# A change to a kernel

A Trainium2 kernel in Tile for eight cores. Each change is traced through the code before it is run; then its result is given, and at the end why.

## The inputs

From the reference program:

~~~python
kernel_name = 'mk_macaron_d1_jaxref_r2_dce682'
~~~

The reference program's inputs, by name, type and shape, before any split over the cores:

~~~text
L0_attn_x: bfloat16 [2, 2048, 2048]
L0_attn_A_log: bfloat16 [2048, 16]
L0_attn_D: bfloat16 [2048]
L0_attn_x_proj_w: bfloat16 [96, 2048]
L0_attn_dt_proj_w: bfloat16 [2048, 64]
L0_attn_dt_proj_b: bfloat16 [2048]
L0_ffn_W_res: bfloat16 [16, 2048]
L0_ffn_W_pre: bfloat16 [4, 2048]
L0_ffn_W_post: bfloat16 [4, 2048]
L0_ffn_H_res_base: bfloat16 [4, 4]
L0_ffn_H_pre_base: bfloat16 [4]
L0_ffn_H_post_base: bfloat16 [4]
L0_ffn_gate: bfloat16 [1]
L0_ffn_W_branch: bfloat16 [512, 512]
~~~

## The kernel

This version passes the check below.

~~~python
from concourse import mybir
import concourse.bass as bass
from concourse.masks import make_identity
from concourse.libnrt import PhysicalAddress
from concourse.replica_groups import logical_to_physical_core_id
from concourse.kernels.custom_comms.operand import get_peer_info
ALU = mybir.AluOpType
AF = mybir.ActivationFunctionType
AX = mybir.AxisListType
bf = mybir.dt.bfloat16
f32 = mybir.dt.float32
GROUPS = [list(range(8))]
NCH = 4
TC = 512
EPS_LN = 1e-5
EPS_RMS = 1.1920929e-07
def input_shard_spec():
    q = ("core_b", "hbm")
    return {
        "L0_attn_A_log": (q, None),
        "L0_attn_D": (q,),
        "L0_attn_dt_proj_w": (q, None),
        "L0_attn_dt_proj_b": (q,),
    }
def kernel(tc, ins, outs):
    nc = tc.nc
    out = outs[0]
    x = ins["L0_attn_x"]
    pid = nc.sync.partition_id()
    from contextlib import ExitStack
    with ExitStack() as st:
        cst = st.enter_context(tc.sbuf_pool(name="cst", bufs=1))
        P1 = st.enter_context(tc.sbuf_pool(name="p1", bufs=1))
        P2 = st.enter_context(tc.sbuf_pool(name="p2", bufs=2))
        SM = st.enter_context(tc.sbuf_pool(name="sm", bufs=8))
        AT = st.enter_context(ExitStack())
        PA = AT.enter_context(tc.sbuf_pool(name="pa", bufs=1))
        PA2 = AT.enter_context(tc.sbuf_pool(name="pa2", bufs=2))
        PB = st.enter_context(tc.psum_pool(name="pb", bufs=2))
        PY = st.enter_context(tc.psum_pool(name="py", bufs=1))
        PM = st.enter_context(tc.psum_pool(name="pm", bufs=2))
        nc.scalar.preload_act_table_set("natural_log_exp_and_others")
        X = []
        for c in range(NCH):
            t = P1.tile([128, 2048], bf, name=f"x{c}")
            for b in range(2):
                nc.sync.dma_start(out=t[b * 64:(b + 1) * 64, :], in_=x[b, bass.ds(pid * 64 + c * TC, 64), :])
            X.append(t)
        idt = cst.tile([128, 128], bf, name="idt")
        make_identity(nc, idt[:])
        eps_ln = cst.tile([128, 1], f32, name="epsln")
        nc.vector.memset(eps_ln[:], EPS_LN)
        eps_rms = cst.tile([128, 1], f32, name="epsrms")
        nc.vector.memset(eps_rms[:], EPS_RMS)
        gate = cst.tile([128, 1], bf, name="gate")
        nc.scalar.dma_start(out=gate[:], in_=ins["L0_ffn_gate"][:].partition_broadcast(128))
        base = cst.tile([128, 24], bf, name="base")
        nc.scalar.dma_start(out=base[:, 0:16], in_=ins["L0_ffn_H_res_base"][:, :].flatten().partition_broadcast(128))
        nc.scalar.dma_start(out=base[:, 16:20], in_=ins["L0_ffn_H_pre_base"][:].partition_broadcast(128))
        nc.scalar.dma_start(out=base[:, 20:24], in_=ins["L0_ffn_H_post_base"][:].partition_broadcast(128))
        wcat = PA.tile([24, 2048], bf, name="wcat", tag="h", bufs=6)
        nc.scalar.dma_start(out=wcat[0:16, :], in_=ins["L0_ffn_W_res"][:, :])
        nc.scalar.dma_start(out=wcat[16:20, :], in_=ins["L0_ffn_W_pre"][:, :])
        nc.scalar.dma_start(out=wcat[20:24, :], in_=ins["L0_ffn_W_post"][:, :])
        xpw = PA.tile([96, 2048], bf, name="xpw", tag="h", bufs=6)
        nc.scalar.dma_start(out=xpw[:], in_=ins["L0_attn_x_proj_w"][:, :])
        wb = cst.tile([128, 4, 512], bf, name="wb")
        nc.scalar.dma_start(out=wb[:], in_=ins["L0_ffn_W_branch"][:, :].rearrange("(k p) n -> p k n", p=128))
        dtw = cst.tile([128, 4, 64], bf, name="dtw")
        nc.scalar.dma_start(out=dtw[:], in_=ins["L0_attn_dt_proj_w"][:, :].rearrange("(j p) r -> p j r", p=128))
        alog = cst.tile([128, 4, 16], bf, name="alog")
        nc.scalar.dma_start(out=alog[:], in_=ins["L0_attn_A_log"][:, :].rearrange("(j p) n -> p j n", p=128))
        dtb_b = cst.tile([128, 4], bf, name="dtb_b")
        nc.scalar.dma_start(out=dtb_b[:], in_=ins["L0_attn_dt_proj_b"][:].rearrange("(j p) -> p j", p=128))
        dsk_b = cst.tile([128, 4], bf, name="dsk_b")
        nc.scalar.dma_start(out=dsk_b[:], in_=ins["L0_attn_D"][:].rearrange("(j p) -> p j", p=128))
        gh = cst.tile([128, 1], f32, name="gh")
        gp = cst.tile([128, 1], f32, name="gp")
        gm = cst.tile([128, 1], f32, name="gm")
        nc.scalar.activation(gp[:], gate[:], AF.Abs)
        nc.scalar.activation(gp[:], gp[:], AF.Exp, scale=-1.0)
        nc.vector.tensor_scalar(gp[:], gp[:], 1.0, None, ALU.add)
        nc.vector.reciprocal(gp[:], gp[:])
        nc.vector.tensor_scalar(gm[:], gate[:], 0.0, None, ALU.is_ge)
        nc.vector.tensor_scalar(gh[:], gm[:], 1.0, -0.5, ALU.mult, ALU.add)
        nc.vector.tensor_scalar(gp[:], gp[:], -0.5, None, ALU.add)
        nc.vector.tensor_tensor(gh[:], gh[:], gp[:], ALU.mult)
        nc.vector.tensor_scalar(gh[:], gh[:], 0.25, None, ALU.add)
        g1 = cst.tile([128, 1], f32, name="g1")
        nc.vector.tensor_scalar(g1[:], gh[:], -1.0, 0.5, ALU.mult, ALU.add)
        eye = cst.tile([128, 16], f32, name="eye")
        nc.vector.memset(eye[:], 0.0)
        for i in range(4):
            nc.vector.tensor_copy(eye[:, i * 5:i * 5 + 1], g1[:])
        wT = cst.tile([128, 16, 24], bf, name="wT")
        xpT = cst.tile([128, 16, 96], bf, name="xpwT")
        dwT = cst.tile([64, 4, 128], bf, name="dwT")
        for k0 in range(0, 16, 8):
            ps = PM.tile([128, 8, 128], bf, name="pm")
            for k in range(8):
                nc.tensor.transpose(ps[:, k, 0:24], wcat[:, (k0 + k) * 128:(k0 + k + 1) * 128], idt[0:24, 0:24])
            nc.vector.tensor_copy(wT[:, k0:k0 + 8, :], ps[:, :, 0:24])
        diagD = cst.tile([128, 4, 128], bf, name="diagD")
        Aneg = cst.tile([128, 4, 16], f32, name="Aneg")
        def diag(dst, src, n):
            nc.gpsimd.affine_select(dst, src.unsqueeze(2).broadcast_to([128, n, 128]), pattern=[[0, n], [-1, 128]],
                                    compare_op=ALU.is_equal, fill=0.0, base=0, channel_multiplier=1)
        def setup_attn():
            for k0 in range(0, 16, 8):
                ps = PM.tile([128, 8, 128], bf, name="pm")
                for k in range(8):
                    nc.tensor.transpose(ps[:, k, 0:96], xpw[:, (k0 + k) * 128:(k0 + k + 1) * 128], idt[0:96, 0:96])
                nc.scalar.copy(xpT[:, k0:k0 + 8, :], ps[:, :, 0:96])
            ps = PM.tile([128, 8, 128], bf, name="pm")
            for j in range(4):
                nc.tensor.transpose(ps[0:64, j, :], dtw[:, j, :], idt[:])
            nc.scalar.copy(dwT[:], ps[0:64, 0:4, :])
            diag(diagD[:], dsk_b[:], 4)
            nc.scalar.activation(Aneg[:].rearrange("p a b -> p (a b)"), alog[:].rearrange("p a b -> p (a b)"), AF.Exp)
            nc.gpsimd.tensor_scalar(Aneg[:], Aneg[:], -1.0, None, ALU.mult)
        def layernorm(xt, xn, r2, mid):
            bs = SM.tile([128, 4, 6], f32, name="bs")
            for k in range(4):
                nc.vector.bn_stats(bs[:, k, :], xt[:, k * 512:(k + 1) * 512])
                if mid:
                    yield
            mv = SM.tile([128, 2], f32, name="mv")
            nc.vector.bn_aggr(mv[:], bs[:].rearrange("p a b -> p (a b)"))
            lv = SM.tile([128, 1], f32, name="lv")
            rs = SM.tile([128, 1], f32, name="rs")
            nm = SM.tile([128, 1], f32, name="nm")
            if mid:
                yield
            nc.scalar.activation(lv[:], mv[:, 1:2], AF.Ln, bias=eps_ln[:])
            nc.scalar.activation(rs[:], lv[:], AF.Exp, scale=-0.5)
            if r2 is not None:
                w = SM.tile([128, 1], f32, name="w")
                nc.scalar.activation(w[:], lv[:], AF.Exp, scale=-1.0)
                nc.scalar.activation(w[:], mv[:, 1:2], AF.Ln, bias=eps_rms[:], scale=w[:])
                nc.scalar.activation(r2[:], w[:], AF.Exp, scale=-0.5)
            if mid:
                yield
            nc.vector.tensor_scalar(nm[:], mv[:, 0:1], rs[:], -1.0, ALU.mult, ALU.mult)
            if mid:
                yield
                nc.scalar.activation(xn[:], xt[:], AF.Identity, bias=nm[:], scale=rs[:])
            else:
                nc.vector.tensor_scalar(xn[:, 0:1024], xt[:, 0:1024], mv[:, 0:1], rs[:], ALU.subtract, ALU.mult)
                nc.scalar.activation(xn[:, 1024:2048], xt[:, 1024:2048], AF.Identity, bias=nm[:], scale=rs[:])
        def transpose_half(xn, h):
            ps = PM.tile([128, 8, 128], bf, name="pm")
            for k in range(8):
                nc.tensor.transpose(ps[:, k, :], xn[:, (h * 8 + k) * 128:(h * 8 + k + 1) * 128], idt[:])
            return ps
        def ffn_pre(xt, xn, Z, i, mid=False):
            r2 = SM.tile([128, 1], f32, name="r2")
            yield from layernorm(xt, xn, r2, mid)
            yield from wait(3)
            xT = PA.tile([128, 16, 128], bf, name="xT")
            for h in range(2):
                ps = transpose_half(xn, h)
                yield
                (nc.scalar.copy if h or mid else nc.vector.tensor_copy)(xT[:, h * 8:(h + 1) * 8, :], ps[:])
                yield
            lg = PM.tile([128, 24], f32, name="pm")
            for k in range(16):
                nc.tensor.matmul(lg[:], xT[:, k, :], wT[:, k, :], start=(k == 0), stop=(k == 15))
            yield
            nc.vector.scalar_tensor_tensor(Z[:, i, :], lg[:], r2[:], base[:], ALU.mult, ALU.add)
            yield
        def bc(ap, n):
            return ap.unsqueeze(2).broadcast_to([ap.shape[0], ap.shape[1], n])
        def rowv(t, T):
            return t[:].rearrange("p a (i j) -> p (a i) j", j=4)
        def colv(t, T):
            return t[:].rearrange("p a (i j) -> p a j i", j=4)
        def chain(Z, coefR, coefP, T, tag):
            v = nc.vector
            G = T * 4
            L = P1.tile([128, T, 16], f32, name=f"L{tag}")
            W = P1.tile([128, T, 16], f32, name=f"W{tag}")
            r = P1.tile([128, G], f32, name=f"r{tag}")
            cc = P1.tile([128, G], f32, name=f"c{tag}")
            s = P1.tile([128, G], f32, name=f"s{tag}")
            Sx = P1.tile([128, T, 8], f32, name=f"Sx{tag}")
            sm = P1.tile([128, T * 2], f32, name=f"smx{tag}")
            Sg = Sx[:].rearrange("p a (b n) -> p a b n", n=4)
            smb = sm[:].rearrange("p (a b) -> p a b", b=2)
            smB = smb.unsqueeze(3).broadcast_to([128, T, 2, 4])
            Zs = Z[:, :, 16:24].rearrange("p a (b n) -> p a b n", n=4)
            v.tensor_scalar(L[:], Z[:, :, 0:16], 10.0, None, ALU.mult)
            v.tensor_reduce(smb, Zs, AX.X, ALU.max)
            yield
            v.tensor_reduce(s[:], rowv(L, T), AX.X, ALU.max)
            v.tensor_tensor(Sg, Zs, smB, ALU.subtract)
            yield
            v.tensor_tensor(rowv(L, T), rowv(L, T), bc(s[:], 4), ALU.subtract)
            nc.scalar.activation(Sx[:], Sx[:], AF.Exp)
            yield
            nc.scalar.activation(W[:], L[:], AF.Exp)
            v.tensor_reduce(smb, Sg, AX.X, ALU.add)
            yield
            v.tensor_reduce(s[:], rowv(W, T), AX.X, ALU.add)
            v.reciprocal(sm[:], sm[:])
            yield
            nc.scalar.activation(s[:], s[:], AF.Ln)
            v.tensor_tensor(Sg, Sg, smB, ALU.mult)
            yield
            v.tensor_tensor(rowv(L, T), rowv(L, T), bc(s[:], 4), ALU.subtract)
            v.tensor_scalar(coefP[:, :, 0:4], Sx[:, :, 0:4], 1.0, None, ALU.mult)
            v.tensor_scalar(coefP[:, :, 4:8], Sx[:, :, 4:8], 0.5, None, ALU.mult)
            yield
            s4 = s[:].rearrange("p (a j) -> p a j", j=4)
            cb = cc[:].rearrange("p (a j) -> p a j", j=4)
            rb = r[:].rearrange("p (a j) -> p a j", j=4)
            def bcol(t3):
                return t3.unsqueeze(2).broadcast_to([128, T, 4, 4])
            def brow(t3):
                return t3.unsqueeze(2).broadcast_to([128, T, 4, 4])
            def m4(t):
                return t[:].rearrange("p a (i j) -> p a i j", j=4)
            v.tensor_reduce(s4, colv(L, T), AX.X, ALU.max)
            yield
            v.tensor_tensor(m4(L), m4(L), bcol(s4), ALU.subtract)
            yield
            nc.scalar.activation(W[:], L[:], AF.Exp)
            yield
            v.tensor_reduce(s4, colv(W, T), AX.X, ALU.add)
            yield
            nc.scalar.activation(s[:], s[:], AF.Ln)
            yield
            v.tensor_tensor(m4(L), m4(L), bcol(s4), ALU.subtract)
            yield
            FL = -42.0
            A = P1.tile([128, T, 16], f32, name=f"A{tag}")
            Lc = P1.tile([128, T, 16], f32, name=f"Lc{tag}")
            G = P1.tile([128, T, 16], f32, name=f"G{tag}")
            RR = P1.tile([128, T, 16], f32, name=f"RR{tag}")
            CR = P1.tile([128, T, 16], f32, name=f"CR{tag}")
            CE = P1.tile([128, T, 16], f32, name=f"CE{tag}")
            RE = P1.tile([128, T, 16], f32, name=f"RE{tag}")
            def fl(t):
                return t[:].rearrange("p a k -> p (a k)")
            def swap(t):
                return t[:].rearrange("p a (j i) -> p a i j", i=4)
            v.memset(RR[:], 0.0)
            v.memset(CR[:], 0.0)
            for it in range(49):
                if it == 0 or it == 25:
                    if it:
                        nc.scalar.activation(rb, m4(RE)[:, :, 0, :], AF.Ln)
                        nc.scalar.activation(cb, m4(CE)[:, :, 0, :], AF.Ln)
                        yield
                        v.tensor_tensor(rb, rb, m4(Lc)[:, :, :, 3], ALU.subtract)
                        v.tensor_tensor(cb, cb, m4(A)[:, :, 3, :], ALU.subtract)
                        yield
                        v.tensor_tensor(rowv(L, T), rowv(L, T), bc(r[:], 4), ALU.add)
                        yield
                        v.tensor_tensor(m4(L), m4(L), bcol(cb), ALU.add)
                        yield
                    v.tensor_scalar(Lc[:], L[:], FL, None, ALU.max)
                    yield
                    v.tensor_tensor(m4(A), m4(Lc), m4(Lc)[:, :, :, 3:4].broadcast_to([128, T, 4, 4]), ALU.subtract)
                    yield
                    v.tensor_tensor(m4(G), m4(A), m4(A)[:, :, 3:4, :].broadcast_to([128, T, 4, 4]), ALU.subtract)
                    nc.scalar.activation(m4(CE), m4(A)[:, :, 3:4, :].broadcast_to([128, T, 4, 4]), AF.Exp)
                    yield
                    v.tensor_tensor(m4(RR)[:, :, :, 1:4], m4(G)[:, :, :, 0:3], m4(G)[:, :, :, 1:4], ALU.subtract)
                    v.tensor_tensor(swap(CR)[:, :, 1:4, :], m4(G)[:, :, 0:3, :], m4(G)[:, :, 1:4, :], ALU.subtract)
                    yield
                    nc.scalar.activation(m4(RR)[:, :, :, 1:4], m4(RR)[:, :, :, 1:4], AF.Exp)
                    nc.scalar.activation(m4(CR)[:, :, :, 1:4], m4(CR)[:, :, :, 1:4], AF.Exp)
                    yield
                v.tensor_tensor_scan(fl(W), fl(RR), fl(CE), 0.0, ALU.mult, ALU.add)
                yield
                v.reciprocal(m4(RE), m4(W)[:, :, :, 3].unsqueeze(2).broadcast_to([128, T, 4, 4]))
                yield
                v.tensor_tensor_scan(fl(W), fl(CR), fl(RE), 0.0, ALU.mult, ALU.add)
                yield
                v.reciprocal(m4(CE), m4(W)[:, :, :, 3].unsqueeze(2).broadcast_to([128, T, 4, 4]))
                yield
            nc.scalar.activation(G[:], G[:], AF.Exp)
            v.tensor_tensor(m4(W), swap(RE), m4(CE), ALU.mult)
            yield
            v.tensor_tensor(W[:], W[:], G[:], ALU.mult)
            yield
            for a in range(T):
                v.scalar_tensor_tensor(coefR[:, a, :], W[:, a, :], gh[:], eye[:], ALU.mult, ALU.add)
            yield
        def together(*gens):
            gens = list(gens)
            while gens:
                for g in list(gens):
                    if next(g, gens) is gens:
                        gens.remove(g)
        YBR = {}
        def ffn_branch(k, xn, cp):
            dpre = P1.tile([128, 4, 128], bf, name="dpre")
            diag(dpre[:], cp[:, 0:4], 4)
            dpost = P1.tile([128, 4, 128], bf, name=f"dpost{k[1]}")
            diag(dpost[:], cp[:, 4:8], 4)
            pp = PM.tile([128, 4, 128], f32, name="pm")
            for cb in range(4):
                for n in range(4):
                    nc.tensor.matmul(pp[:, cb, :], xn[:, n * 512 + cb * 128:n * 512 + (cb + 1) * 128], dpre[:, n, :],
                                     start=(n == 0), stop=(n == 3))
            xp = P1.tile([128, 4, 128], bf, name="xpre")
            nc.scalar.copy(xp[:], pp[:])
            py = PM.tile([128, 512], f32, name="pm")
            for cb in range(4):
                nc.tensor.matmul(py[:], xp[:, cb, :], wb[:, cb, :], start=(cb == 0), stop=(cb == 3))
            y = P1.tile([128, 512], bf, name=f"ybr{k[1]}")
            nc.scalar.copy(y[:], py[:])
            YBR[k] = (dpost, y)
        def wait(n):
            for _ in range(n):
                yield
        def ffn_mix(k, xt, xn, cr, xo):
            dpost, y = YBR[k]
            dgr = []
            for s in range(4):
                d = P2.tile([128, 4, 128], bf, name="dgr", bufs=4)
                diag(d[:], cr[:, s * 4:s * 4 + 4], 4)
                dgr.append(d)
            yield from wait(5)
            for s in range(4):
                po = PM.tile([128, 512], f32, name="pm")
                nc.tensor.matmul(po[:], idt[:], xt[:, s * 512:(s + 1) * 512], start=True, stop=False)
                nc.tensor.matmul(po[:], dpost[:, s, :], y[:], start=False, stop=False)
                for j in range(4):
                    nc.tensor.matmul(po[:], dgr[s][:, j, :], xn[:, j * 512:(j + 1) * 512], start=False, stop=(j == 3))
                yield
                nc.scalar.copy(xo[:, s * 512:(s + 1) * 512], po[:])
                yield
        ASRC = [PA.tile([128, 8, 5, 64], bf, name=f"asrc{i}") for i in range(2)]
        for i in range(2):
            nc.gpsimd.memset(ASRC[i][96:128, :, 4, :], 0.0)
        REC, YSRC, YDST = [None] * NCH, [None] * NCH, [None] * NCH
        def attn_send(c, x1, mid):
            xn = XN[c]
            yield from layernorm(x1, xn, None, mid)
            yield from wait(3)
            src = ASRC[c % 2]
            for h in range(2):
                ps = transpose_half(xn, h)
                yield
                for b in range(2):
                    (nc.scalar.copy if b or mid else nc.vector.tensor_copy)(
                        src[:, b * 4 + h * 2:b * 4 + h * 2 + 2, 0:4, :],
                        ps[:].rearrange("p (q j) (b t) -> p q j b t", j=4, b=2)[:, :, :, b, :])
                yield
            px = PM.tile([96, 2, 64], f32, name="pm")
            for k in range(16):
                q, j = k // 4, k % 4
                nc.tensor.matmul(px[:], xpT[:, k, :],
                                 src[:].rearrange("p (b q) j t -> p b q j t", b=2)[:, :, q, j, :], start=(k == 0), stop=(k == 15))
            yield
            for b in range(2):
                (nc.scalar.copy if b or mid else nc.vector.tensor_copy)(
                    src[0:96, b * 4:b * 4 + 4, 4, :], px[:, b, :].unsqueeze(1).broadcast_to([96, 4, 64]))
            yield
            rec = PA2.tile([128, 8, 5, 64], bf, name="arec")
            with tc.collective(replica_groups=GROUPS, shared_outs=[rec[:]], sems=1) as cc:
                (sem,) = cc.sems
                inc = cc.remote_dma_broadcast_einops(
                    rec[:].rearrange("p r j t -> p r (j t)"), src[:].rearrange("p r j t -> p r (j t)"),
                    remote_sem=sem, rearrange="R p S f -> S p R f")
                cc.wait_inc(sem, inc, acquire=[rec[:]])
            REC[c] = rec
            yield
        carry = cst.tile([128, 4, 16], bf, name="carry")
        CUR, PREP = {}, [None] * NCH
        GDONE = [0] * NCH
        def refill(c, g, Bt, cd):
            cb = PA.tile([128, 4, TC], bf, name=f"Cb{g}")
            nc.sync.dma_start(out=cb[:].rearrange("p n t -> p (n t)"),
                              in_=cd[4 * g:4 * g + 4, :].flatten().partition_broadcast(128))
            d = PA.tile([128, 4, 4, 128], bf, name=f"dgB{g}")
            diag(d[:].rearrange("p a n t -> p (a n) t"), Bt[:, g, :], 16)
            CUR[c, g] = (cb, d)
        def prep(c):
            rec = REC[c]
            v = nc.vector if c == 0 else nc.gpsimd
            cd = nc.dram_tensor(f"cd{c}", [16, TC], bf)
            nc.sync.dma_start(out=cd[:, :].rearrange("n (r t) -> n r t", r=8), in_=rec[80:96, :, 4, :])
            Bt = PA2.tile([128, 4, 16], bf, name="Bt")
            pt = PM.tile([128, 4, 96], bf, name="pm")
            for tb in range(4):
                for u in range(2):
                    nc.tensor.transpose(pt[u * 64:(u + 1) * 64, tb, :], rec[0:96, 2 * tb + u, 4, :], idt[0:96, 0:96])
            yield
            nc.scalar.copy(Bt[:].rearrange("p g (b n) -> p g b n", n=4), pt[:, :, 64:80].rearrange("p b (g n) -> p g b n", n=4))
            yield
            dtxs = []
            def part_a(j):
                dt = PA.tile([128, TC], f32, name="dt", bufs=8)
                dtx = PA2.tile([128, TC], bf, name="dtx", bufs=4)
                pd = PM.tile([128, TC], f32, name="pm")
                nc.tensor.matmul(pd[:], dwT[:, j, :], rec[0:64, :, 4, :], start=True, stop=True)
                yield
                az = PA.tile([128, TC], f32, name="az")
                rz = PA.tile([128, TC], f32, name="rz")
                nc.scalar.activation(az[:], pd[:], AF.Abs, bias=dtb[:, j:j + 1])
                nc.scalar.activation(rz[:], pd[:], AF.Relu, bias=dtb[:, j:j + 1])
                if c:
                    yield
                nc.scalar.activation(az[:], az[:], AF.Exp, scale=-1.0)
                nc.scalar.activation(az[:], az[:], AF.Ln, bias=1.0)
                v.tensor_tensor(dt[:], az[:], rz[:], ALU.add)
                v.tensor_tensor(dtx[:].rearrange("p (r t) -> p r t", r=8), dt[:].rearrange("p (r t) -> p r t", r=8),
                                rec[:, :, j, :], ALU.mult)
                if c == 0 and j == 0:
                    refill(c, 0, Bt, cd)
                dtxs.append((dt, dtx))
                yield
            def part_b(j):
                dt, dtx = dtxs[j]
                dtxT = PA2.tile([128, 4, 128], bf, name="dtxT", bufs=8)
                pt = PM.tile([128, 4, 128], bf, name="pm")
                for tb in range(4):
                    nc.tensor.transpose(pt[:, tb, :], dtx[:, tb * 128:(tb + 1) * 128], idt[:])
                yield
                nc.scalar.copy(dtxT[:], pt[:])
                DT[c, j] = (dt, dtxT)
                yield
            if c == 0:
                for j in range(4):
                    yield from part_a(j)
                    yield from part_b(j)
            else:
                for j in range(4):
                    yield from part_a(j)
                yield from wait(3)
                for j in range(4):
                    yield
                    yield from part_b(j)
            for g in range(1 if c == 0 else 0, 4):
                while c and GDONE[c - 1] <= g:
                    yield
                refill(c, g, Bt, cd)
                yield
        DT, PYT, PEND = {}, {}, []
        items = [(c, g, j) for c in range(NCH) for g in range(4) for j in range(4)]
        def flush():
            c, g, j, h = PEND.pop(0)
            if g == 0:
                PYT[c, j] = PY.tile([128, TC], f32, name=f"py{j}")
                nc.tensor.matmul(PYT[c, j][:], diagD[:, j, :], REC[c][:, :, j, :], start=True, stop=False)
            y = PYT[c, j]
            for m in range(4):
                nc.tensor.matmul(y[:], idt[:], h[:, m, :], start=False, stop=(g == 3 and m == 3))
            if g < 3:
                return
            if j == 0:
                YSRC[c] = PA2.tile([128, 8, 4, 64], bf, name="ysrc")
            nc.scalar.copy(YSRC[c][:, :, j, :], y[:].rearrange("p (r t) -> p r t", r=8))
            if j < 3:
                return
            ysrc = YSRC[c]
            ydst = PA.tile([128, 8, 4, 64], bf, name="ydst")
            with tc.collective(replica_groups=GROUPS, shared_outs=[ydst[:]], sems=1) as cc:
                (sem,) = cc.sems
                inc = cc.remote_dma_broadcast_einops(
                    ydst[:].rearrange("p r j t -> p r (j t)"), ysrc[:].rearrange("p r j t -> p r (j t)"),
                    remote_sem=sem, rearrange="R p S f -> S p R f")
                cc.wait_inc(sem, inc, acquire=[ydst[:]])
            YDST[c] = ydst
        def attention(c, pump):
            def need(d, k):
                for _ in range(200):
                    if k in d:
                        return d[k]
                    pump()
                assert False, k
            AQ = {}
            def expo(i):
                _, g, j = items[i // 4]
                dt, _ = need(DT, (c, j))
                a = PA.tile([128, TC], f32, name="a", bufs=9)
                nc.scalar.activation(a[:], dt[:], AF.Exp, scale=Aneg[:, j, g * 4 + i % 4:g * 4 + i % 4 + 1])
                AQ[i] = a
            nxt = i0 = c * 64
            for it in range(c * 16, c * 16 + 16):
                _, g, j = items[it]
                Cb, dgB = need(CUR, (c, g))
                _, dtxT = need(DT, (c, j))
                h = PA.tile([128, 4, TC], bf, name="h", bufs=6)
                for m in range(4):
                    n = g * 4 + m
                    ahead = it * 4 + m + (6 if c or it >= 4 else 2)
                    while nxt <= min(ahead, i0 + 63):
                        expo(nxt)
                        nxt += 1
                    a = AQ.pop(it * 4 + m)
                    pb = PB.tile([128, TC], f32, name="pb")
                    for tb in range(4):
                        nc.tensor.matmul(pb[:, tb * 128:(tb + 1) * 128], dtxT[:, tb, :], dgB[:, tb, m, :], start=True, stop=True)
                    nc.vector.tensor_tensor_scan(h[:, m, :], a[:], pb[:],
                                                 0.0 if c == 0 else carry[:, j, n:n + 1], ALU.mult, ALU.add)
                    pump()
                v = nc.vector if j == 3 and g >= 2 else nc.gpsimd
                if c < NCH - 1:
                    v.tensor_copy(carry[:, j, g * 4:g * 4 + 4], h[:, :, TC - 1])
                v.tensor_tensor(h[:], h[:], Cb[:], ALU.mult)
                PEND.append((c, g, j, h))
                if len(PEND) > 3:
                    flush()
                if j == 3:
                    GDONE[c] = g + 1
        def add_y(c, xt):
            while YDST[c] is None:
                yield
            if c < NCH - 1:
                yield from wait(10)
            ydst = YDST[c]
            v5 = ydst[:].rearrange("p (b q) j t -> p b q j t", b=2)
            for h in range(2):
                ps = PM.tile([128, 8, 128], bf, name="pm")
                for k in range(8):
                    q, j = (h * 8 + k) // 4, k % 4
                    for b in range(2):
                        nc.tensor.transpose(ps[b * 64:(b + 1) * 64, k, :], v5[:, b, q, j, :], idt[:])
                yield
                nc.vector.tensor_tensor(xt[:, h * 1024:(h + 1) * 1024], xt[:, h * 1024:(h + 1) * 1024],
                                        ps[:].rearrange("p k t -> p (k t)"), ALU.add)
                yield
        dtb = cst.tile([128, 4], f32, name="dtb")
        nc.vector.tensor_copy(dtb[:], dtb_b[:])
        def seq(*gens):
            for g in gens:
                yield from g() if callable(g) else g
        def run(gen):
            for _ in gen:
                pass
        XN = [P1.tile([128, 2048], bf, name=f"xn{c}") for c in range(NCH)]
        GRP = [(0, [0]), (1, [1, 2, 3])]
        def chain_tiles(tag, T):
            return (P1.tile([128, T, 24], f32, name=f"Z{tag}"), P1.tile([128, T, 16], f32, name=f"cR{tag}"),
                    P1.tile([128, T, 8], f32, name=f"cP{tag}"))
        ZA, ZB = chain_tiles("a", 1), chain_tiles("b", 3)
        run(ffn_pre(X[0], XN[0], ZA[0], 0))
        together(seq(chain(*ZA, 1, "s1")),
                 seq(*[ffn_pre(X[c], XN[c], ZB[0], c - 1, True) for c in range(1, 4)], chain(*ZB, 3, "s3")))
        setup_attn()
        zi = [(ZA, 0)] + [(ZB, c - 1) for c in range(1, NCH)]
        for c, (z, i) in enumerate(zi):
            ffn_branch((1, c), XN[c], z[2][:, i, :])
        def tok1(c):
            z, i = zi[c]
            yield from ffn_mix((1, c), X[c], XN[c], z[1][:, i, :], X[c])
            yield from attn_send(c, X[c], c > 0)
        run(tok1(0))
        Z2A, Z2B = chain_tiles("c", 3), chain_tiles("d", 1)
        def tok2(c):
            yield from add_y(c, X[c])
            yield from ffn_pre(X[c], XN[c], Z2A[0] if c < 3 else Z2B[0], c if c < 3 else 0, c < 3)
        def preps():
            for c in range(NCH):
                while REC[c] is None:
                    yield
                if c:
                    yield from wait(8)
                yield from prep(c)
        streams = [preps(), seq(tok1(1), tok1(2), tok1(3), tok2(0), tok2(1), tok2(2))]
        def pump():
            for s in streams:
                next(s, None)
        with tc.manual_schedule(engines={mybir.EngineType.PE, mybir.EngineType.Activation, mybir.EngineType.Pool,
                                         mybir.EngineType.DVE}):
            for c in range(NCH):
                attention(c, pump)
        while PEND:
            flush()
        for s in streams:
            run(s)
        def lag(n, gen):
            for _ in range(n):
                yield
            yield from gen
        together(chain(*Z2A, 3, "s3"), lag(40, seq(tok2(3), chain(*Z2B, 1, "s1"))))
        AT.close()
        with tc.sbuf_pool(name="po", bufs=1, reuse_waits="tile") as PO:
            og = [PO.tile([128, 8, 2048], bf, name=f"og{c}") for c in range(NCH)]
            with tc.collective(replica_groups=GROUPS, shared_outs=[o[:] for o in og], sems=NCH) as cc:
                for c in range(NCH):
                    z, i = (Z2A, c) if c < 3 else (Z2B, 0)
                    ffn_branch((2, c), XN[c], z[2][:, i, :])
                    run(ffn_mix((2, c), X[c], XN[c], z[1][:, i, :], X[c]))
                for c in range(NCH):
                    for arm in tc.SwitchCoreId([mybir.EngineType.Pool]):
                        r = arm.logical % 8
                        root = PhysicalAddress.from_phys(
                            logical_to_physical_core_id(arm.logical - r, arm.node_id_4), node_id=arm.node_id_4)
                        peer = get_peer_info(arm.pa, root)
                        cc.remote_dma(og[c][:, r, :], X[c][:], remote_sem=cc.sems[c], pid=peer.peer_pid,
                                      routing_id=peer.peer_routing_id, dma_engine_mask=peer.peer_dma_mask)
                        if r == 0:
                            srcs = [PhysicalAddress.from_phys(logical_to_physical_core_id(arm.logical + k, arm.node_id_4),
                                                              node_id=arm.node_id_4) for k in range(8)]
                            cc.wait_inc(cc.sems[c], sum(bin(get_peer_info(s, root).peer_dma_mask).count("1") for s in srcs),
                                        acquire=[og[c][:]])
                    with tc.If(pid == 0):
                        for b in range(2):
                            nc.sync.dma_start(
                                out=out[b, c * TC:(c + 1) * TC, :].rearrange("(r t) d -> t r d", r=8),
                                in_=og[c][b * 64:(b + 1) * 64, :, :])
~~~

## The check

Each version is built for the chip and then run in the instruction-level simulator with its race detector on. The run must end, and the outputs must be finite and agree with the reference within bounds. A version can fail by a data race, a semaphore race, a deadlock, NaN or inf, wrong values, a read of memory that it has not written, or a refusal by the build. The simulator fills memory that was never written with NaN and refuses most reads of bytes that still belong to an earlier tile. Tile gives a tile its slot at its first write; tiles of one tag take their slots in the order in which the code first writes them, while other ready work may be reordered; a deadlock over slots is found when the kernel is built. The race detector takes semaphore waits and drains, with what follows from them, as order. Queue order serves between TensorE's matmuls and transposes, except in the row-tile case below; on another engine it does not order a compute instruction's write after an earlier compute instruction's read, whatever the distance. It also counts as data races, when nothing orders them, two engines on one PSUM bank and 32-partition quadrant, reads included; two matmuls from different row tiles of one tiling mode into one bank and quadrant; and two Pool instructions in which different Q7 cores both read or both write the same 16 partitions, the cores being counted from each operand's start partition. A wait on an engine's compute instruction covers its earlier compute instructions. Most reads of SBUF or PSUM bytes last written under another tensor's name are refused, padding included.

## Change 1, to the kernel above

~~~diff
--- before.py
+++ after.py
@@ -32,7 +32,7 @@
         cst = st.enter_context(tc.sbuf_pool(name="cst", bufs=1))
         P1 = st.enter_context(tc.sbuf_pool(name="p1", bufs=1))
         P2 = st.enter_context(tc.sbuf_pool(name="p2", bufs=2))
-        SM = st.enter_context(tc.sbuf_pool(name="sm", bufs=8))
+        SM = st.enter_context(tc.sbuf_pool(name="sm", bufs=6))
         AT = st.enter_context(ExitStack())
         PA = AT.enter_context(tc.sbuf_pool(name="pa", bufs=1))
         PA2 = AT.enter_context(tc.sbuf_pool(name="pa2", bufs=2))
@@ -118,43 +118,54 @@
             diag(diagD[:], dsk_b[:], 4)
             nc.scalar.activation(Aneg[:].rearrange("p a b -> p (a b)"), alog[:].rearrange("p a b -> p (a b)"), AF.Exp)
             nc.gpsimd.tensor_scalar(Aneg[:], Aneg[:], -1.0, None, ALU.mult)
-        def layernorm(xt, xn, r2, mid):
-            bs = SM.tile([128, 4, 6], f32, name="bs")
-            for k in range(4):
-                nc.vector.bn_stats(bs[:, k, :], xt[:, k * 512:(k + 1) * 512])
-                if mid:
-                    yield
-            mv = SM.tile([128, 2], f32, name="mv")
-            nc.vector.bn_aggr(mv[:], bs[:].rearrange("p a b -> p (a b)"))
+        def layernorm(xt, xn, r2, sums=None):
             lv = SM.tile([128, 1], f32, name="lv")
             rs = SM.tile([128, 1], f32, name="rs")
             nm = SM.tile([128, 1], f32, name="nm")
-            if mid:
-                yield
-            nc.scalar.activation(lv[:], mv[:, 1:2], AF.Ln, bias=eps_ln[:])
+            if sums is None:
+                bs = SM.tile([128, 4, 6], f32, name="bs")
+                for k in range(4):
+                    nc.vector.bn_stats(bs[:, k, :], xt[:, k * 512:(k + 1) * 512])
+                    yield
+                mv = SM.tile([128, 2], f32, name="mv")
+                nc.vector.bn_aggr(mv[:], bs[:].rearrange("p a b -> p (a b)"))
+                mean, var = mv[:, 0:1], mv[:, 1:2]
+                yield
+            else:
+                ng = SM.tile([128, 1], f32, name="ng")
+                ss = SM.tile([128, 1], f32, name="ss")
+                vr = SM.tile([128, 1], f32, name="vr")
+                sj = SM.tile([128, 4], f32, name="sj")
+                nc.scalar.activation(sj[:], sums[:], AF.Identity, scale=-1.0 / 2048, accum_out=ng[:])
+                yield
+                nc.scalar.activation(xn[:], xt[:], AF.Square, bias=ng[:], accum_out=ss[:])
+                yield
+                nc.scalar.activation(vr[:], ss[:], AF.Identity, scale=1.0 / 2048)
+                var = vr[:]
+            nc.scalar.activation(lv[:], var, AF.Ln, bias=eps_ln[:])
             nc.scalar.activation(rs[:], lv[:], AF.Exp, scale=-0.5)
             if r2 is not None:
                 w = SM.tile([128, 1], f32, name="w")
                 nc.scalar.activation(w[:], lv[:], AF.Exp, scale=-1.0)
-                nc.scalar.activation(w[:], mv[:, 1:2], AF.Ln, bias=eps_rms[:], scale=w[:])
+                nc.scalar.activation(w[:], var, AF.Ln, bias=eps_rms[:], scale=w[:])
                 nc.scalar.activation(r2[:], w[:], AF.Exp, scale=-0.5)
-            if mid:
-                yield
-            nc.vector.tensor_scalar(nm[:], mv[:, 0:1], rs[:], -1.0, ALU.mult, ALU.mult)
-            if mid:
-                yield
+            yield
+            if sums is None:
+                nc.vector.tensor_scalar(nm[:], mean, rs[:], -1.0, ALU.mult, ALU.mult)
+                yield
+                nc.vector.tensor_scalar(xn[:, 0:1024], xt[:, 0:1024], mean, rs[:], ALU.subtract, ALU.mult)
+                nc.scalar.activation(xn[:, 1024:2048], xt[:, 1024:2048], AF.Identity, bias=nm[:], scale=rs[:])
+            else:
+                nc.scalar.activation(nm[:], ng[:], AF.Identity, scale=rs[:])
                 nc.scalar.activation(xn[:], xt[:], AF.Identity, bias=nm[:], scale=rs[:])
-            else:
-                nc.vector.tensor_scalar(xn[:, 0:1024], xt[:, 0:1024], mv[:, 0:1], rs[:], ALU.subtract, ALU.mult)
-                nc.scalar.activation(xn[:, 1024:2048], xt[:, 1024:2048], AF.Identity, bias=nm[:], scale=rs[:])
         def transpose_half(xn, h):
             ps = PM.tile([128, 8, 128], bf, name="pm")
             for k in range(8):
                 nc.tensor.transpose(ps[:, k, :], xn[:, (h * 8 + k) * 128:(h * 8 + k + 1) * 128], idt[:])
             return ps
-        def ffn_pre(xt, xn, Z, i, mid=False):
+        def ffn_pre(xt, xn, Z, i, mid=False, sums=None):
             r2 = SM.tile([128, 1], f32, name="r2")
-            yield from layernorm(xt, xn, r2, mid)
+            yield from layernorm(xt, xn, r2, sums)
             yield from wait(3)
             xT = PA.tile([128, 16, 128], bf, name="xT")
             for h in range(2):
@@ -273,11 +284,21 @@
                     yield
                 v.tensor_tensor_scan(fl(W), fl(RR), fl(CE), 0.0, ALU.mult, ALU.add)
                 yield
-                v.reciprocal(m4(RE), m4(W)[:, :, :, 3].unsqueeze(2).broadcast_to([128, T, 4, 4]))
+                if T > 1:
+                    v.reciprocal(rb, m4(W)[:, :, :, 3])
+                    yield
+                    v.tensor_copy(m4(RE), bcol(rb))
+                else:
+                    v.reciprocal(m4(RE), bcol(m4(W)[:, :, :, 3]))
                 yield
                 v.tensor_tensor_scan(fl(W), fl(CR), fl(RE), 0.0, ALU.mult, ALU.add)
                 yield
-                v.reciprocal(m4(CE), m4(W)[:, :, :, 3].unsqueeze(2).broadcast_to([128, T, 4, 4]))
+                if T > 1:
+                    v.reciprocal(cb, m4(W)[:, :, :, 3])
+                    yield
+                    v.tensor_copy(m4(CE), bcol(cb))
+                else:
+                    v.reciprocal(m4(CE), bcol(m4(W)[:, :, :, 3]))
                 yield
             nc.scalar.activation(G[:], G[:], AF.Exp)
             v.tensor_tensor(m4(W), swap(RE), m4(CE), ALU.mult)
@@ -315,7 +336,7 @@
         def wait(n):
             for _ in range(n):
                 yield
-        def ffn_mix(k, xt, xn, cr, xo):
+        def ffn_mix(k, xt, xn, cr, xo, sums=None):
             dpost, y = YBR[k]
             dgr = []
             for s in range(4):
@@ -330,15 +351,16 @@
                 for j in range(4):
                     nc.tensor.matmul(po[:], dgr[s][:, j, :], xn[:, j * 512:(j + 1) * 512], start=False, stop=(j == 3))
                 yield
-                nc.scalar.copy(xo[:, s * 512:(s + 1) * 512], po[:])
+                nc.scalar.activation(xo[:, s * 512:(s + 1) * 512], po[:], AF.Identity,
+                                     accum_out=None if sums is None else sums[:, s:s + 1])
                 yield
         ASRC = [PA.tile([128, 8, 5, 64], bf, name=f"asrc{i}") for i in range(2)]
         for i in range(2):
             nc.gpsimd.memset(ASRC[i][96:128, :, 4, :], 0.0)
         REC, YSRC, YDST = [None] * NCH, [None] * NCH, [None] * NCH
-        def attn_send(c, x1, mid):
+        def attn_send(c, x1, mid, sums=None):
             xn = XN[c]
-            yield from layernorm(x1, xn, None, mid)
+            yield from layernorm(x1, xn, None, sums)
             yield from wait(3)
             src = ASRC[c % 2]
             for h in range(2):
@@ -377,10 +399,14 @@
                               in_=cd[4 * g:4 * g + 4, :].flatten().partition_broadcast(128))
             d = PA.tile([128, 4, 4, 128], bf, name=f"dgB{g}")
             diag(d[:].rearrange("p a n t -> p (a n) t"), Bt[:, g, :], 16)
-            CUR[c, g] = (cb, d)
+            cw = None
+            if c:
+                cw = PA.tile([128, 4, 4], bf, name=f"cw{g}")
+                nc.gpsimd.tensor_tensor(cw[:], carry[:, :, g * 4:g * 4 + 4], A0[c][:, :, g * 4:g * 4 + 4], ALU.mult)
+            CUR[c, g] = (cb, d, cw)
         def prep(c):
             rec = REC[c]
-            v = nc.vector if c == 0 else nc.gpsimd
+            v = nc.gpsimd
             cd = nc.dram_tensor(f"cd{c}", [16, TC], bf)
             nc.sync.dma_start(out=cd[:, :].rearrange("n (r t) -> n r t", r=8), in_=rec[80:96, :, 4, :])
             Bt = PA2.tile([128, 4, 16], bf, name="Bt")
@@ -422,6 +448,10 @@
                 yield
                 nc.scalar.copy(dtxT[:], pt[:])
                 DT[c, j] = (dt, dtxT)
+                if c:
+                    if j == 0:
+                        A0[c] = PA2.tile([128, 4, 16], f32, name="A0")
+                    nc.scalar.activation(A0[c][:, j, :], Aneg[:, j, :], AF.Exp, scale=dt[:, 0:1])
                 yield
             if c == 0:
                 for j in range(4):
@@ -439,7 +469,7 @@
                     yield
                 refill(c, g, Bt, cd)
                 yield
-        DT, PYT, PEND = {}, {}, []
+        DT, PYT, PEND, A0 = {}, {}, [], {}
         items = [(c, g, j) for c in range(NCH) for g in range(4) for j in range(4)]
         def flush():
             c, g, j, h = PEND.pop(0)
@@ -482,7 +512,7 @@
             nxt = i0 = c * 64
             for it in range(c * 16, c * 16 + 16):
                 _, g, j = items[it]
-                Cb, dgB = need(CUR, (c, g))
+                Cb, dgB, cw = need(CUR, (c, g))
                 _, dtxT = need(DT, (c, j))
                 h = PA.tile([128, 4, TC], bf, name="h", bufs=6)
                 for m in range(4):
@@ -494,11 +524,13 @@
                     a = AQ.pop(it * 4 + m)
                     pb = PB.tile([128, TC], f32, name="pb")
                     for tb in range(4):
-                        nc.tensor.matmul(pb[:, tb * 128:(tb + 1) * 128], dtxT[:, tb, :], dgB[:, tb, m, :], start=True, stop=True)
-                    nc.vector.tensor_tensor_scan(h[:, m, :], a[:], pb[:],
-                                                 0.0 if c == 0 else carry[:, j, n:n + 1], ALU.mult, ALU.add)
+                        nc.tensor.matmul(pb[:, tb * 128:(tb + 1) * 128], dtxT[:, tb, :], dgB[:, tb, m, :], start=True,
+                                         stop=(tb > 0 or c == 0))
+                        if tb == 0 and c:
+                            nc.tensor.matmul(pb[:, 0:1], idt[:], cw[:, j, m:m + 1], start=False, stop=True)
+                    nc.vector.tensor_tensor_scan(h[:, m, :], a[:], pb[:], 0.0, ALU.mult, ALU.add)
                     pump()
-                v = nc.vector if j == 3 and g >= 2 else nc.gpsimd
+                v = nc.vector if j == 3 and g == 3 else nc.gpsimd
                 if c < NCH - 1:
                     v.tensor_copy(carry[:, j, g * 4:g * 4 + 4], h[:, :, TC - 1])
                 v.tensor_tensor(h[:], h[:], Cb[:], ALU.mult)
@@ -507,22 +539,21 @@
                     flush()
                 if j == 3:
                     GDONE[c] = g + 1
-        def add_y(c, xt):
+        def add_y(c, xt, sums):
             while YDST[c] is None:
                 yield
             if c < NCH - 1:
                 yield from wait(10)
-            ydst = YDST[c]
-            v5 = ydst[:].rearrange("p (b q) j t -> p b q j t", b=2)
-            for h in range(2):
-                ps = PM.tile([128, 8, 128], bf, name="pm")
-                for k in range(8):
-                    q, j = (h * 8 + k) // 4, k % 4
+            v5 = YDST[c][:].rearrange("p (b q) j t -> p b q j t", b=2)
+            for q in range(4):
+                ps = PM.tile([128, 512], f32, name="pm")
+                nc.tensor.matmul(ps[:], idt[:], xt[:, q * 512:(q + 1) * 512], start=True, stop=False)
+                for j in range(4):
                     for b in range(2):
-                        nc.tensor.transpose(ps[b * 64:(b + 1) * 64, k, :], v5[:, b, q, j, :], idt[:])
-                yield
-                nc.vector.tensor_tensor(xt[:, h * 1024:(h + 1) * 1024], xt[:, h * 1024:(h + 1) * 1024],
-                                        ps[:].rearrange("p k t -> p (k t)"), ALU.add)
+                        nc.tensor.matmul(ps[b * 64:(b + 1) * 64, j * 128:(j + 1) * 128], v5[:, b, q, j, :], idt[:],
+                                         start=False, stop=(j == 3))
+                yield
+                nc.scalar.activation(xt[:, q * 512:(q + 1) * 512], ps[:], AF.Identity, accum_out=sums[:, q:q + 1])
                 yield
         dtb = cst.tile([128, 4], f32, name="dtb")
         nc.vector.tensor_copy(dtb[:], dtb_b[:])
@@ -539,7 +570,7 @@
                     P1.tile([128, T, 8], f32, name=f"cP{tag}"))
         ZA, ZB = chain_tiles("a", 1), chain_tiles("b", 3)
         run(ffn_pre(X[0], XN[0], ZA[0], 0))
-        together(seq(chain(*ZA, 1, "s1")),
+        together(chain(*ZA, 1, "s1"),
                  seq(*[ffn_pre(X[c], XN[c], ZB[0], c - 1, True) for c in range(1, 4)], chain(*ZB, 3, "s3")))
         setup_attn()
         zi = [(ZA, 0)] + [(ZB, c - 1) for c in range(1, NCH)]
@@ -547,13 +578,17 @@
             ffn_branch((1, c), XN[c], z[2][:, i, :])
         def tok1(c):
             z, i = zi[c]
-            yield from ffn_mix((1, c), X[c], XN[c], z[1][:, i, :], X[c])
-            yield from attn_send(c, X[c], c > 0)
-        run(tok1(0))
-        Z2A, Z2B = chain_tiles("c", 3), chain_tiles("d", 1)
+            sums = SM.tile([128, 4], f32, name="sums") if c else None
+            yield from ffn_mix((1, c), X[c], XN[c], z[1][:, i, :], X[c], sums)
+            yield from attn_send(c, X[c], c > 0, sums)
+        with tc.high_priority():
+            run(tok1(0))
+        Z2 = [(chain_tiles("c", 3), [0, 1, 2]), (chain_tiles("d", 1), [3])]
+        z2 = [(z, k.index(c)) for c in range(NCH) for z, k in Z2 if c in k]
         def tok2(c):
-            yield from add_y(c, X[c])
-            yield from ffn_pre(X[c], XN[c], Z2A[0] if c < 3 else Z2B[0], c if c < 3 else 0, c < 3)
+            sums = SM.tile([128, 4], f32, name="sums")
+            yield from add_y(c, X[c], sums)
+            yield from ffn_pre(X[c], XN[c], z2[c][0][0], z2[c][1], c < 3, sums)
         def preps():
             for c in range(NCH):
                 while REC[c] is None:
@@ -561,7 +596,7 @@
                 if c:
                     yield from wait(8)
                 yield from prep(c)
-        streams = [preps(), seq(tok1(1), tok1(2), tok1(3), tok2(0), tok2(1), tok2(2))]
+        streams = [preps(), seq(wait(10), tok1(1), tok1(2), tok1(3), tok2(0), tok2(1), tok2(2))]
         def pump():
             for s in streams:
                 next(s, None)
@@ -573,17 +608,13 @@
             flush()
         for s in streams:
             run(s)
-        def lag(n, gen):
-            for _ in range(n):
-                yield
-            yield from gen
-        together(chain(*Z2A, 3, "s3"), lag(40, seq(tok2(3), chain(*Z2B, 1, "s1"))))
+        together(chain(*Z2[0][0], 3, "s3"), seq(wait(40), tok2(3), chain(*Z2[1][0], 1, "s1")))
         AT.close()
         with tc.sbuf_pool(name="po", bufs=1, reuse_waits="tile") as PO:
             og = [PO.tile([128, 8, 2048], bf, name=f"og{c}") for c in range(NCH)]
             with tc.collective(replica_groups=GROUPS, shared_outs=[o[:] for o in og], sems=NCH) as cc:
                 for c in range(NCH):
-                    z, i = (Z2A, c) if c < 3 else (Z2B, 0)
+                    z, i = z2[c]
                     ffn_branch((2, c), XN[c], z[2][:, i, :])
                     run(ffn_mix((2, c), X[c], XN[c], z[1][:, i, :], X[c]))
                 for c in range(NCH):
~~~

### Trace

1. Hunks in order.
 - SM goes from `bufs=8` to `bufs=6`.
 - `layernorm` gains a `sums` path on ScalarE, with tags ng, ss, vr and sj, and new yield counts.
 - `ffn_pre` and `attn_send` pass `sums`.
 - `chain` splits the broadcast reciprocal for T>1 through `rb` and `cb`.
 - `ffn_mix` evacuates with Identity and an optional `accum_out`.
 - `refill` builds `cw{g}` from carry and `A0`, and CUR becomes a triple.
 - `prep` uses GpSimd for every c. `part_b` writes `A0`.
 - `attention` adds a one-column matmul and scans from 0.0. The (g=2, j=3) product moves to GpSimd.
 - `add_y` accumulates on TensorE in four f32 banks.
 - `tok1(0)` runs under high priority. Z2 is regrouped, the token stream starts with `wait(10)`, and `lag` becomes `wait(40)`.

2. Space, in bytes per partition with 32-byte rounding.
 - P1: x and xn 32768, dpre/dpost/xpre/ybr 10240, chain scratch 736+2048, Z/cR/cP 1536, giving 47328.
 - P2: 4096. cst: 11712.
 - PA: h 24576, xT 4096, asrc 10240, Cb 16384, dgB 16384, dt 16384, az/rz 4096, a 18432, ydst 4096, cw 128, giving 114816.
 - PA2: arec 10240, Bt 256, dtx 4096, dtxT 8192, ysrc 8192, A0 512, giving 31488.
 - SM: (96 + 11·32)·6 = 2688.
 - Total 212128, against about 212,800, so it fits by about 700 bytes. The old total was 211104. PSUM stays at 2+4+2 banks.

3. New statistics. `sums[:, s:s+1]` receives the sum of each 512-column block, and all four blocks are written before `layernorm` starts. `sj` with scale -1/2048 and `accum_out=ng` gives -mean. Square with bias `ng` gives the sum of squared deviations, and `vr` divides it by 2048. `nm = ng*rs` equals -mean·rs. All accumulators are f32. Does the Square output in `xn` destroy something live? In `tok1` the ffn_mix matmuls on `xn` come first; in `tok2` the attn_send transposes do. The last activation rewrites all 2048 columns. Values agree.

4. Chain. `bcol(rb)` is `[128,T,4,4]`, the shape that the old `unsqueeze(2)` gave. At it=25 `rb` and `cb` are rewritten by Ln from RE and CE before use, so the scratch values do not matter. Closed.

5. Carry. The old scan gave h0 = a0·carry + pb0. The new one starts from 0.0, with pb column 0 raised by carry·A0, where A0 = exp(Aneg·dt[:,0]) is a's first column. Is the add a real add? The tb=0 matmul starts and sets the bits of columns 0–127; the `start=False` matmul on `pb[:, 0:1]` follows before tb=1's `start=True`. The Trainium skill's PSUM page says a later start clears bits over the bank but not data, so column 0 keeps its sum. `idt` and `cw` are both bf16 with K=128. Correct.

6. Who writes `cw` before its read? For c>0, refill(c,g) runs only once `GDONE[c-1] > g`, which is set after j=3's carry copy of that group. All four A0 rows come from part_b, before the refill loop. The carry write of chunk c, group g follows `need(CUR,(c,g))`. cw{g} is reused only after GDONE of its group. GpSimd's operands are all SBUF. Closed.

7. `add_y`. The first matmul covers 128×512 with start, setting every bit. The following ones write 64×128 pieces with K=128 and start=False: out = v5.T @ I, the transpose, added to xt. Partition starts 0 and 64 are column tiles, not row tiles, so queue order serves. Columns 0–383 get no stop of their own, only the one at j==3 on the last columns; on hardware the same PSUM page gives last_mm no effect. The read of `ps` comes after a yield. xt is overwritten after its matmul read, a dependency Tile tracks.

8. pm slots with two buffers: each stream holds at most one tile across a yield (`pd`, `pt`, `ps`, `po`, `px`, `lg`), as two streams need. SM tags are used one after another, so six slots are enough.

9. Pump timing, since yields moved. New tok1 takes 13+3+3+4+3 = 26 yields after the initial 10, so arec sends fall at pumps 36, 62, 88; the old ones fell at 30, 60, 90. prep(1) therefore starts six pumps later, at 45, and refill(1,0) runs at 74. Attention 0 ends at pump 72, so `need` adds two pumps, far below 200. Chunk 1's item 3 then spans pumps 87–90.

10. Can the third reuse of arec close a cycle? REC[3]'s collective is written at pump 88 and takes REC[1]'s slot, last read by the g=0 flush of j=3 at the end of item 6. That flush needs item 3's GpSimd product, written after pump 90. If the send is queued on GpSimd ahead of that product and blocks there, it is a deadlock; in the old code the send at 90 followed the product at 88. `remote_dma_broadcast_einops` does not show its issuing engine or where its readiness wait stands, so the printed lines do not settle this.

11. ydst has one buffer: YDST[0] is set at item 2 of chunk 1; add_y(0) reads it by about pump 107; YDST[1] comes some 64 pumps after YDST[0]. It stays ahead.

12. Operand legality: activation with an AP scale or bias and an f32 `accum_out` is ordinary for ScalarE. `z2` lists entries in order of c, with indices 0, 1, 2 and 0.

13. Weighing. Values, space, bits and sources close. The riskiest new access is the one-column accumulation into `pb[:, 0:1]`, closed by its place directly after the tb==0 start matmul. The remaining doubt is the moved arec send of step 10, a possible build deadlock that is not certain from the lines. The forecast is a pass, with deadlock as the main alternative.

Verdict before the run: it passes the check (chance of passing: 60 in 100).

### Result

The version deadlocked.

~~~text
concourse.bass_interp.DeadlockException: Deadlock detected!
Tile Cb0_3124 (needed by I-3125, InstDMACopy from kernel.py::398) is waiting for a slot of tag 'Cb0' (without tag= or offset=, a tile's tag is its name) of pool 'pa' (bufs=1); all of that tag's slots are held by Cb0_2396.
Tile Cb1_3148 (needed by I-3149, InstDMACopy from kernel.py::398) is waiting for a slot of tag 'Cb1' (without tag= or offset=, a tile's tag is its name) of pool 'pa' (bufs=1); all of that tag's slots are held by Cb1_2431.
Tile Cb2_3251 (needed by I-3252, InstDMACopy from kernel.py::398) is waiting for a slot of tag 'Cb2' (without tag= or offset=, a tile's tag is its name) of pool 'pa' (bufs=1); all of that tag's slots are held by Cb2_2447.
Tile Cb3_3431 (needed by I-3432, InstDMACopy from kernel.py::398) is waiting for a slot of tag 'Cb3' (without tag= or offset=, a tile's tag is its name) of pool 'pa' (bufs=1); all of that tag's slots are held by Cb3_2470.
Tile az_2730 (needed by I-2732, InstActivation from kernel.py::429) is waiting for a slot of tag 'az' (without tag= or offset=, a tile's tag is its name) of pool 'pa' (bufs=1); all of that tag's slots are held by az_2681.
Tile pm_2806 (needed by I-2807, InstMatmult from kernel.py::425) is waiting for a slot of tag 'pm' (without tag= or offset=, a tile's tag is its name) of pool 'pm' (bufs=2); all of that tag's slots are held by pm_2719, pm_2758.
Tile arec_2667 (needed by I-2668, InstRemoteDMABroadcastHostgenTriggerAnt from kernel.py::385) is waiting for a slot of tag 'arec' (without tag= or offset=, a tile's tag is its name) of pool 'pa2' (bufs=2); all of that tag's slots are held by arec_1815, arec_2235.
If the tiles on a line above must be live at the same time, raise bufs= for their tag or give some of them another tag.
Core 0, ins I-2669, InstRegisterAlu from kernel.py::385 deadlocked waiting for instruction I-2668, InstRemoteDMABroadcastHostgenTriggerAnt from kernel.py::385 to start in instruction I-2669
[cut]
~~~

## Trying a fix

Step 10 names the fault: arec_2667, chunk 3's send at pump 88, waits for arec_1815 (REC[1]). The edge differs: az_2730 needs prep(2)'s add, likely behind the send on Pool, and pm_2806 stops PE before item 6's flush. The send must follow its slot's last reader.

~~~diff
--- before.py
+++ after.py
@@ -382,4 +382,6 @@
                     src[0:96, b * 4:b * 4 + 4, 4, :], px[:, b, :].unsqueeze(1).broadcast_to([96, 4, 64]))
             yield
+            while c > 1 and (c - 2, 3) not in PYT:
+                yield
             rec = PA2.tile([128, 8, 5, 64], bf, name="arec")
             with tc.collective(replica_groups=GROUPS, shared_outs=[rec[:]], sems=1) as cc:
~~~

PYT[c-2, 3] exists only once the last reader of REC[c-2] is emitted, so the send depends on earlier instructions alone. Chunk 2 is unaffected; chunk 3's send moves from pump 88 to 103, and prep(3) starts near 148. add_y(0) ends near 122, before ydst is rewritten near 150. No space is added. The risk left is a hidden fault in the untested PSUM additions or accumulator outputs. Chance of passing: 77 in 100.

The patched version passed the check.

The run confirms that ordering chunk 3's send after the `diagD` matmul that last reads `REC[1]` removes the deadlock, and that the PSUM additions and accumulator outputs pass; it was not run on a chip. The patch cures the fault. It gives up the early overlap of that send, and add_y(0) starts later too. `ydst`, with one slot, still relies on pump counts and could take a like guard.

## Why change 1 failed

The deciding rule comes from the code and the message: under `manual_schedule` the listed engines keep the written order, so a tile whose slot is freed only by a later-written reader can stop everything between. Before change 1 the send at pump 90 broke that order too, but prep(2)'s az of j=3 came at pump 94, after every `expo` up to chunk 1's item 6, so PE still reached the flush.

On a chip. The build stops while the instructions are being ordered, so no program exists and nothing reaches a chip.

The trace in hindsight. Step 10 had the right tag, slot and reader, then left it: "the printed lines do not settle this." The trace did not follow what lies behind a blocked send. The counts of steps 9 and 10, with prep(2) added from its start at pump 86, place its Pool add, its next az and its last pd between the send and the flush. With step 10's own supposition that the send is queued on GpSimd, that closes the cycle. The printed lines do not name the send's engine; that it holds Pool is inferred from `az_2681`, which stays held until the Pool add written after the send.

Step 10's link is also wrong: the `diagD` matmul of that flush is written before the `h` matmuls of item 3, so item 3's GpSimd product is not what it needs. `REC[3]` is also the second reuse of an `arec` slot, not the third.

Step 8 closed too soon. It counted pm tiles held across a yield, not tiles whose ScalarE readers are stuck behind the single `az` slot. The pump counts themselves, 36, 62 and 88, hold. The patched version passed, so no second fault was hidden.

To carry over. When a change moves yields in hand-ordered engine streams, place each first write that reuses a slot, a send's included, against the last written reader of the tile that holds the slot, and if the write comes first, follow the tags with few slots behind it on every ordered engine until that reader is reached or blocked.
